# A change to a kernel

A Trainium2 kernel in raw Bass. Each change is traced through the code before it is run; then its result is given, and at the end why.

## The inputs

From the reference program:

~~~python
kernel_name = 'mk_adaln_ffn_d2_seqx_r8_3b3c16'
~~~

The reference program's inputs, by name, type and shape:

~~~text
x: float32 [32, 32, 256]
itok_B_0_7: int32 [32]
L0_cond_weights: float32 [8, 32, 32]
L0_ffn_Wr: float32 [8, 256]
L0_ffn_Wg: float32 [8, 176, 256]
L0_ffn_Wu: float32 [8, 176, 256]
L0_ffn_Wd: float32 [8, 256, 176]
L1_cond_Wg: float32 [256, 1024]
L1_cond_Wu: float32 [256, 1024]
L1_cond_Wd: float32 [1024, 256]
L1_cond_Ag: float32 [8, 256, 16]
L1_cond_Bg: float32 [8, 16, 1024]
L1_cond_Au: float32 [8, 256, 16]
L1_cond_Bu: float32 [8, 16, 1024]
L1_cond_Ad: float32 [8, 1024, 16]
L1_cond_Bd: float32 [8, 16, 256]
L1_ffn_router_w: float32 [16, 256]
L1_ffn_w_gate: float32 [16, 256, 176]
L1_ffn_w_up: float32 [16, 256, 176]
L1_ffn_w_down: float32 [16, 176, 256]
L1_ffn_sh_gate: float32 [256, 704]
L1_ffn_sh_up: float32 [256, 704]
L1_ffn_sh_down: float32 [704, 256]
L1_ffn_sh_gate_w: float32 [256, 1]
~~~

## The kernel

This version passes the check below. Parts that the changes do not touch are left out, as marked.

~~~python
from contextlib import ExitStack
import numpy as np
import concourse.bass as bass
from concourse import mybir
F32 = mybir.dt.float32
F32R = mybir.dt.float32r
BF16 = mybir.dt.bfloat16
I32 = mybir.dt.int32
U32 = mybir.dt.uint32
ALU = mybir.AluOpType
ACT = mybir.ActivationFunctionType
AX_X = mybir.AxisListType.X
P = 128
H = 256
KH = H // P
B, S = 32, 32
N = B * S
NT = N // P
HALF = N // 2
BG = P // S
SUBJ = 8
# ... lines 22 to 24 left out
CAP = max(1, int(1.25 * (N * 2 / E0)))
# ... lines 26 to 29 left out
L0, COND, SH = 0, 1, 2
# ... lines 31 to 33 left out
SLOT_TILES = N * K1 // P + E1 - 1
# ... lines 35 to 38 left out
GU_N = 2 * I_EXP
SLOT_COLS = SLOT_TILES + SLOT_TILES % 2
ROUTE_N = 2 * SLOT_COLS
NA = 4
OH_HALF = K1 // 2
# ... lines 44 to 47 left out
WMAX = max(WIDTH.values())
# ... lines 49 to 52 left out
SM_SPLIT = SM_BD + H
SM_R0 = 0
SM_R1 = SM_R0 + KH * E0
R_N = SM_R1 + KH * LOGIT1
WD_CUT = -(-K1 * NT * (SLOT_COLS + ROUTE_N) // (4 * H))
WD_EXPERTS = ((WD_CUT, E1), (0, WD_CUT))
X_TOK_AT = 6 * 2 * H
CS_ID, CS_TRI, CS_N = 0, P, 2 * P
# ... lines 61 to 67 stand in the diff
CT_TOK = CT_TILE + SLOT_COLS
CT_DUMP = CT_TOK + NT * K1
CT_P1 = CT_DUMP + SLOT_TILES
CT_N = CT_P1 + 1
W1_PIECES = NC[COND]
# ... lines 73 to 75 left out
def build(nc, d):
    with ExitStack() as ctx:
        def sb(name, shape, dt=F32):
            return ctx.enter_context(nc.sbuf_tensor(name, shape, dt))
        def sem(name):
            return ctx.enter_context(nc.semaphore(name))
        cst = sb("cst", [P, CS_N])
        cst0 = sb("cst0", [P, CI_N])
        idx_i = sb("idx_i", [P, B], I32)
        idx_f = sb("idx_f", [P, B])
        tri = sb("tri", [P, P], BF16)
        ones = sb("ones", [P, P], BF16)
        cst1 = sb("cst1", [P, CT_N])
        def sb_under(name, shape, dt):
            with nc.sbuf_tensor(name, shape, dt) as store:
# ... lines 91 to 93 left out
        w1_gu1 = sb("w1_gu1", [P, E1 * GU_N])
        oh_val_store = sb_under("oh_val_store", [P, K1 * NT * (SLOT_COLS + ROUTE_N)], BF16)
        lora_store = sb_under("lora_store", [P, E1 * 2 * H], F32R)
        w1_dn = sb("w1_dn", [P, E1 * 2 * H])
        def carve(store, sizes):
            at, parts_of = 0, []
            for n in sizes:
                parts_of.append(store[:, at:at + n])
                at += n
# ... lines 103 to 110 stand in the diff
        la_hi, small_hi, la_lo = carve(lora_store, [2 * N, SM_SPLIT, 2 * N])
        small_lo = lora_store[:, E1 * 2 * H - SM_SPLIT:]
        x_tok = x_tok.rearrange("p (t h) -> p t h", t=NT)
        la = la.rearrange("p (j n) -> p j n", j=2)
# ... lines 115 to 130 stand in the diff
        r_ex = sb("r_ex", [P, NT, E1 + 1 + K1])
        r_w = sb("r_w", [P, NT, K1])
        r_logit = sb("r_logit", [P, NT, LOGIT1])
        r_sum = sb("r_sum", [P, NT])
        r_rec = sb("r_rec", [P, NT])
# ... lines 136 to 144 left out
        sg_b = sb("sg_b", [P, N])
        multi = sb("multi", [P, NT, E1], BF16)
        r_cmp = sb("r_cmp", [P, E1, E1])
# ... lines 148 to 154 left out
        slot_i = sb("slot_i", [P, K1, NT], I32)
        place_i = sb("place_i", [P, 2, K1, NT], I32)
# ... lines 157 to 162 left out
        own = sb("own", [1, SLOT_TILES], I32)
        empty = sb("empty", [P, SLOT_TILES])
        choice = sb("choice", [P, SLOT_TILES], I32)
        y_row = sb("y_row", [P, SLOT_TILES])
        get_i = sb("get_i", [P, SLOT_TILES], I32)
        get = sb("get", [P, SLOT_TILES], I32)
        put = sb("put", [P, SLOT_TILES], U32)
        w_raw = [sb(f"w_raw{i}", [P, WMAX]) for i in range(2)]
        w_hi = [sb(f"w_hi{i}", [P, WMAX], F32R) for i in range(2)]
        w_lo = [sb(f"w_lo{i}", [P, WMAX], F32R) for i in range(2)]
        silu = [sb(f"silu{i}", [P, HALF]) for i in range(2)]
        hid = [sb(f"hid{i}", [P, HALF]) for i in range(2)]
        hid_hi = [sb(f"hid_hi{i}", [P, HALF], F32R) for i in range(2)]
        hid_lo = [sb(f"hid_lo{i}", [P, HALF], F32R) for i in range(2)]
        oh_row = oh_row_store[:].rearrange("p (r k t) -> p r k t", k=K1, t=NT)
        oh_tile, oh_val = carve(oh_val_store, [K1 * NT * SLOT_COLS, K1 * NT * ROUTE_N])
# ... lines 179 to 186 stand in the diff
        xgT_lo = [sb(f"xgT_lo{i}", [P, P], F32R) for i in range(2)]
        xgT_1 = [sb(f"xgT_1{i}", [P, P]) for i in range(2)]
        t_silu = [silu[i][:, 0:I_EXP] for i in range(2)]
        t_hid = [hid[i][:, 0:I_EXP] for i in range(2)]
        t_hidT = [sb(f"t_hidT{i}", [HALF_I, 2, P]) for i in range(2)]
        t_out = [w_raw[i][:, q * H:(q + 1) * H] for i, q in ((0, 1), (1, 0), (1, 1), (0, 0))]
        base = act_f[:].rearrange("p k n -> p (k n)").rearrange("p (t h) -> p t h", t=NT)
        late_f = xT[:].rearrange("p k n -> p (k n)")
        late_silu = [silu[0][:], silu[1][:], late_f[:, 0:HALF], late_f[:, HALF:2 * HALF]]
        late_hid = [hid[0][:], hid[1][:], late_f[:, 2 * HALF:3 * HALF], late_f[:, 3 * HALF:]]
        diags = w1_dn[:, 3 * K1 * H:3 * K1 * H + (NT - ON_PE) * K1 * P]
        own_cmp = act_f[0:1, 0, 0:SLOT_TILES * E1].rearrange("p (i e) -> p i e", e=E1)
        y_in = [v.rearrange("p (k h) -> p k h", k=K1) for v in carve(w1_gu1, [K1 * H] * 5) + carve(w1_dn, [K1 * H] * 3)]
        def bank(name):
            return ctx.enter_context(nc.psum_tensor(name, [P, 512], F32))
        Y = [[bank(f"y{m}{s}") for s in range(2)] for m in range(KH)]
# ... lines 203 to 208 stand in the diff
        xgT_ps = [GU[1][1][:, i * H:(i + 1) * H] for i in range(2)]
# ... lines 210 to 216 stand in the diff
        s_w1 = [sem(f"w1_split_landed{k}") for k in range(W1_PIECES)]
        s_w1g, s_w1d = sem("w1_whole_landed"), sem("w1_down_landed")
        s_w1h, s_w1l = sem("w1_hi_ready"), sem("w1_lo_ready")
        s_x2t, s_x2c, s_x2 = sem("x2_turned"), sem("x2_in_sbuf"), sem("x2_in_dram")
        s_ohs, s_slot, s_ids = sem("slot_onehots"), sem("slots_done"), sem("ids_ready")
# ... lines 222 to 232 left out
        s_out = sem("out_written")
        s_whi, s_whd = sem("w_hi_ready"), sem("w_hi_down_ready")
        s_wg, s_w = sem("w_gate_up_split"), sem("w_split")
        s_small = sem("small_split")
        s_g, s_u, s_d = sem("gate_done"), sem("up_done"), sem("down_done")
# ... lines 238 to 244 stand in the diff
        s_cb16 = sem("consts_ready")
        s_logit, s_lgc, s_rlg, s_exp = sem("logits_done"), sem("logits_read"), sem("shifted_ready"), sem("exp_done")
        s_oh, s_rank = sem("onehot_ready"), sem("rank_done")
        s_cmb, s_cmbT, s_cmbS = sem("comb_ready"), sem("combT_done"), sem("combT_split_in_sbuf")
        s_cmbF, s_sel, s_sprd, s_sprS = sem("combT_in_sbuf"), sem("sel_ready"), sem("comb_spread"), sem("comb_spread_sbuf")
# ... lines 250 to 255 left out
        sum_ps = [GU[0][0], GU[0][1], GU[1][0], GU[1][1]]
# ... lines 257 to 259 left out
        def half(s):
            return slice(s * HALF, (s + 1) * HALF)
# ... lines 262 to 265 left out
        def pair(st, n, s):
            return GU[s if st == L0 or isinstance(n, int) and n == 2 * C0[COND] + 1 else 0]
        def run_tiles(step):
            for i in range(SLOT_TILES):
                step(i, i % RING)
        def gu_cols(st):
            return slice(0, 2 * KIN[st] * P)
        def split_cols(q):
# ... lines 274 to 283 stand in the diff
        def tile(i):
            return bass.ds(i, 1)
        def isa(i, lo):
            return not isinstance(i, int) or i >= lo
# ... lines 288 to 290 left out
            for c in range(first, last):
                chunk(C0[st] + c, (C0[st] + c) % 2)
        def wait_pos(eng, s, v):
            if not isinstance(v, int) or v > 0:
# ... lines 295 to 303 stand in the diff
                wait_pos(sp, s_w, c - 1)
                sp.dma_start(w_raw[par][:, 0:WIDTH[st]], d["w"][st][bass.ds(c - C0[st], 1)]
                             .rearrange("a p n -> (a p) n")).then_inc(s_raw[par], 16)
            def raw_first(st):
                for c in range(C0[st], C0[st] + 2):
                    raw(st, c, c % 2)
            def combs(st, c, par):
                wait_pos(sp, s_h, 2 * c - 2)
                for e, a, b in comb_rows(c):
# ... lines 313 to 319 stand in the diff
            sp.dma_start(small, d["small"]).then_inc(s_in["small"], 16)
            for c in range(2, 4):
                raw(L0, c, c % 2)
            sp.dma_start(xT[:], d["xT"]).then_inc(s_in["xT"], 16)
            sp.wait_ge(s_cmbF, 2)
            sp.dma_start(d["scr"], combT[0:E0, :]).then_inc(s_scr, 16)
            sp.wait_ge(s_scr, 16)
# ... lines 327 to 333 left out
            sp.dma_start(cst1[:], d["cst1"]).then_inc(s_in["cst1"], 16)
            raw_first(COND)
            sp.wait_ge(s_h, 2 * NC[L0])
            def w1_piece(k):
                n = W1_EXP * GU_N
                sp.dma_start(w1_raw[:, k * n:(k + 1) * n], d["w1_gu"][:, k * n:(k + 1) * n]).then_inc(s_w1[k], 16)
                at = E1 * GU_N + k * n
                sp.dma_start(w1_gu1[:, k * n:(k + 1) * n], d["w1_gu"][:, at:at + n]).then_inc(s_w1g, 16)
# ... lines 342 to 351 left out
            sp.wait_ge(s_x2c, 4)
            sp.dma_start(d["x2"].rearrange("(t p) h -> p t h", p=P), x_tok[:]).then_inc(s_x2, 16)
            raw(SH, C0[SH] + 4, C0[SH] % 2)
            sp.wait_ge(s_bd, 2)
            sp.wait_ge(s_x2, 16)
            def w1_dn_piece(k):
                w = slice(*(e * 2 * H for e in WD_EXPERTS[k]))
                sp.dma_start(w1_dn[0:HALF_I, w], d["w1_dn"][:, w]).then_inc(s_w1d, 16)
            w1_dn_piece(0)
            sp.wait_ge(s_slot, 2)
            w1_dn_piece(1)
            c, par = C0[SH] + 5, (C0[SH] + 5) % 2
            sp.wait_ge(s_w, c - 1)
            for w in (tail_cols, dn_cols(SH)):
                sp.dma_start(w_raw[par][:, w], d["w"][SH][c - C0[SH], :, w]).then_inc(s_raw[par], 16)
            for j in range(RING):
                sp.wait_ge(s_y[j], 16 * len(range(j, SLOT_TILES, RING)))
            for t in range(NT):
                sp.dma_start(y_in[t], d["y_k"][0:N * K1].rearrange("(n k) h -> n k h", k=K1)[t * P:(t + 1) * P]
                             ).then_inc(s_fin[t], 16)
            for t in range(NT):
                sp.wait_ge(s_fadd[t], K1 + 1 if t < ON_PE else 2)
                sp.dma_start(d["out"][t * P:(t + 1) * P], base[:, t]).then_inc(s_out, 16)
# ... lines 375 to 383 stand in the diff
                    nc.gpsimd.tensor_tensor(w_lo[par][:, w], w_raw[par][:, w], w_hi[par][:, w].bitcast(F32),
                                            ALU.subtract).then_inc(split, 1)
            low(L0, 0, 0)
            low(L0, 1, 1)
            pool.wait_ge(s_in["small"], 16)
            nc.gpsimd.tensor_copy(small_hi[:], small).then_inc(s_small, 1)
            pool.wait_ge(s_small, 1)
            nc.gpsimd.tensor_tensor(small_lo[:], small, small_hi[:].bitcast(F32),
# ... lines 392 to 406 left out
            def gather(i, j):
                if i >= XG:
                    pool.wait_ge(t_xT, i - XG + 1)
                nc.gpsimd.indirect_dma_start(xg[j], None, d["x2"], bass.IndirectOffsetOnAxis(ap=get[:, i:i + 1], axis=0)
                                             ).then_inc(t_in[j], 16)
            def scatter(i, j):
                pool.wait_ge(t_put, i + 1)
                nc.gpsimd.indirect_dma_start(d["y_k"], bass.IndirectOffsetOnAxis(ap=put[:, i:i + 1], axis=0), t_out[j], None
# ... lines 415 to 426 left out
        def _(act):
            A = nc.scalar
            def round_gate_up(st, c, par):
# ... lines 430 to 432 left out
                A.activation(w_hi[par][:, w], w_raw[par][:, w], ACT.Copy).then_inc(s_whi, 1)
            def round_down(st, c, par):
                wait_pos(act, s_d, 2 * c - 2)
                w = dn_cols(st)
                A.activation(w_hi[par][:, w], w_raw[par][:, w], ACT.Copy).then_inc(s_whd, 1)
            def round_weights(st, c, par):
                round_gate_up(st, c, par)
                round_down(st, c, par)
# ... lines 441 to 452 left out
            def chunk_of(st, nxt=None):
                def chunk(c, par):
                    for s in range(2):
                        silu_of(st, 2 * c + s, s)
                        hid_high(st, 2 * c + s, s)
                        if s == (nxt == COND):
                            round_weights(st if nxt is None else nxt, c + 1, 1 - par)
                return chunk
            def units(st, first):
# ... lines 462 to 477 stand in the diff
                silu_of(L0, n, n % 2)
                if n == 1:
                    for s in range(2):
                        act.wait_ge(s_cmbS, s + 1)
# ... lines 482 to 492 left out
            for s in range(2):
                for m in range(KH):
                    act.wait_ge(s_x1, s * KH + m + 1)
                    A.activation(act_hi[:, m, half(s)], xT[:, m, half(s)], ACT.Copy).then_inc(s_acth, 1)
# ... lines 497 to 536 left out
            sized(round_weights, 1)
# ... lines 538 to 555 left out
            def step(i, j):
# ... lines 557 to 569 left out
                if isinstance(i, int) and i == 2:
# ... lines 571 to 573 left out
                    A.activation(w_hi[par][:, tail_cols], w_raw[par][:, tail_cols], ACT.Copy).then_inc(s_whi, 1)
            run_tiles(step)
            act.wait_ge(t_hd, SLOT_TILES)
            for u in range(4):
# ... lines 578 to 582 left out
                gate = GU[s][0][0:SH_TAIL if tail else P]
                A.activation(late_silu[u][rows(tail)], gate, ACT.Silu).then_inc(s_silu, 1)
                if u == 1:
                    act.wait_ge(t_dn, SLOT_TILES)
                    for t in range(ON_PE, NT):
                        for k in range(K1):
                            A.activation(diag(t, k), cst[:, CS_ID:CS_ID + P], ACT.Copy, scale=r_w[:, t, k:k + 1]).then_inc(s_diag, 1)
        @block.vector
        def _(dve):
            count = [0]
            def chain(ins):
                count[0] += 1
                ins.then_inc(s_chain, 1)
# ... lines 596 to 620 stand in the diff
            V.memset(ones[:], 1.0).then_inc(s_cb16, 1)
            dve.wait_ge(s_in["sel"], 16)
            V.tensor_copy(sel[0:CB_N], sel_raw[0:CB_N]).then_inc(s_sel, 1)
            def act_low(base, src):
                for s in range(2):
# ... lines 626 to 629 left out
            def shift(lg, ne):
                chain(V.reduce_max(r_max[:], lg, axis=AX_X))
                return V.tensor_tensor(r_lg[:, :, 0:ne], lg, r_max[:].unsqueeze(2).broadcast_to([P, NT, ne]),
                                       ALU.subtract)
            def softmax(ne, j):
                dve.wait_ge(s_exp, j)
                chain(V.reduce_sum(r_sum[:], r_ex[:, :, 0:ne], axis=AX_X))
                chain(V.reciprocal(r_rec[:], r_sum[:]))
                chain(V.tensor_tensor(r_gate[:, :, 0:ne], r_ex[:, :, 0:ne],
                                      r_rec[:].unsqueeze(2).broadcast_to([P, NT, ne]), ALU.mult))
# ... lines 640 to 649 left out
            def onehot(out, ne, k):
                iota = cst0[:, CI_IOTA:CI_IOTA + ne].unsqueeze(1).broadcast_to([P, NT, ne])
                return V.tensor_tensor(out[:, k, :, 0:ne], iota,
                                       r_idf[:, :, k].unsqueeze(2).broadcast_to([P, NT, ne]), ALU.is_equal)
# ... lines 654 to 657 left out
            def product(st, n, s, out, tail=False):
# ... lines 659 to 661 left out
                V.tensor_tensor(out[rows(tail)], silu[s][rows(tail)], up[rows(tail)], ALU.mult).then_inc(s_prod, 1)
            def weigh(st, c, par, s, src):
# ... lines 664 to 668 left out
                V.tensor_tensor(hid[s][:], src[:], comb_b[par][:, half(s)], ALU.mult).then_inc(s_h, 1)
# ... lines 670 to 674 left out
            def unit(st, c, par, s, tail=False):
                n = 2 * c + s
                product(st, n, s, prod[s] if st == L0 else hid[s], tail)
                if st == L0:
                    weigh(st, c, par, s, prod[s])
# ... lines 680 to 689 left out
            product(L0, 0, 0, prod[0])
# ... lines 691 to 693 left out
            for k in range(K0):
                ins = V.scalar_tensor_tensor(out=r_kept[:, k, :, 0:E0], in0=rank[:, k], scalar=float(CAP),
                                             in1=r_ohb[:, k], op0=ALU.is_le, op1=ALU.mult)
            chain(ins)
            for k in range(K0):
                ins = V.tensor_tensor(r_oh[:, k, :, 0:E0], r_kept[:, k, :, 0:E0],
                                      r_top[:, :, k].unsqueeze(2).broadcast_to([P, NT, E0]), ALU.mult)
# ... lines 701 to 706 left out
            product(L0, 1, 1, prod[1])
            product(L0, 2, 0, prod[2])
            product(L0, 3, 1, prod[3])
            for s in range(2):
                weigh(L0, 0, 0, s, prod[s])
# ... lines 712 to 714 left out
            for s in range(2):
                weigh(L0, 1, 1, s, prod[2 + s])
# ... lines 717 to 719 left out
            dve.wait_ge(s_in["xT"], 16)
            for s in range(2):
                dve.wait_ge(s_d, 2 * C0[COND] - 1 + s)
                for m in range(KH):
                    V.tensor_tensor(xT[:, m, half(s)], xT[:, m, half(s)], Y[m][s][:], ALU.add).then_inc(s_x1, 1)
                for m in range(KH):
                    dve.wait_ge(s_acth, 4 + s * KH + m + 1)
                    V.tensor_tensor(act_lo[:, m, half(s)], xT[:, m, half(s)], act_hi[:, m, half(s)].bitcast(F32),
                                    ALU.subtract).then_inc(s_actl, 1)
            dve.wait_ge(s_cb16, 3)
            def keep_adapter(j, s, ps):
                mask = lmask[:, s * B // 2:(s + 1) * B // 2].unsqueeze(2).broadcast_to([P, B // 2, S])
                V.tensor_tensor(la[:, j, half(s)].rearrange("p (b t) -> p b t", t=S),
                                ps[:].rearrange("p (b t) -> p b t", t=S), mask, ALU.mult).then_inc(s_lam, 1)
# ... lines 734 to 745 left out
            dve.wait_ge(s_in["cst1"], 16)
            V.tensor_copy(row_e[:], cst1[:, CT_ROW:CT_ROW + P].unsqueeze(2).broadcast_to([P, P, NT])).then_inc(s_ct, 1)
            V.tensor_copy(tile_e[:], cst1[:, CT_TILE:CT_TILE + SLOT_COLS].unsqueeze(2).broadcast_to([P, SLOT_COLS, NT])
                          ).then_inc(s_ct, 1)
            V.tensor_copy(planes[:].rearrange("p k t -> p (k t)"), cst1[:, CT_TOK:CT_TOK + NT * K1]).then_inc(s_ct, 1)
# ... lines 751 to 768 left out
            def weights_low(k, w, rounded, split):
# ... lines 770 to 772 left out
                V.tensor_tensor(w_lo[par][:, w], w_raw[par][:, w], w_hi[par][:, w].bitcast(F32),
# ... lines 774 to 788 left out
            dim = [P, K1, NT, E1]
            chain(V.tensor_tensor(r_oh[:], cst0[:, CI_IOTA:CI_IOTA + E1].unsqueeze(1).unsqueeze(1).broadcast_to(dim),
                                  r_idf[:, :, 0:K1].rearrange("p t k -> p k t").unsqueeze(3).broadcast_to(dim), ALU.is_equal))
# ... lines 792 to 794 left out
            V.tensor_tensor(r_lg[:, :, 0:E1], r_logit[:, :, 0:E1], peak.broadcast_to([P, NT, E1]), ALU.subtract)
            V.tensor_scalar(r_lg[:, :, E1], r_logit[:, :, E1], -1.0, None, ALU.mult)
            V.tensor_tensor(r_lg[:, :, E1 + 1:], r_top[:, :, 0:K1], peak.broadcast_to([P, NT, K1]),
# ... lines 798 to 800 left out
            dim = [P, E1, NT]
            chain(V.tensor_tensor(r_thr[:], count_ps.unsqueeze(2).broadcast_to(dim),
                                  cst1[:, CT_THR:CT_THR + NT].unsqueeze(1).broadcast_to(dim), ALU.is_gt))
            chain(V.reduce_sum(tiles[:], r_thr[:], axis=AX_X))
            chain(V.tensor_tensor(r_cmp[:], tiles[:].unsqueeze(1).broadcast_to([P, E1, E1]),
                                  cst1[:, CT_LT:CT_LT + E1 * E1].rearrange("p (e f) -> p e f", e=E1), ALU.mult))
            chain(V.reduce_sum(ahead[:], r_cmp[:], axis=AX_X))
            V.tensor_tensor(upto[:], ahead[:], tiles[:], ALU.add)
            chain(V.tensor_scalar(first[:], ahead[:], float(P), -1.0, ALU.mult, ALU.add))
            chain(V.tensor_tensor(slot[:], rank1_ps.rearrange("p (t e) -> p t e", t=NT),
                                  first[:].unsqueeze(1).broadcast_to([P, NT, E1]), ALU.add))
            shared_prod(0, 1)
            chain(V.tensor_tensor(r_kept[:].rearrange("p k t e -> p k (t e)"), r_oh[:].rearrange("p k t e -> p k (t e)"),
                                  slot[:].rearrange("p t e -> p (t e)").unsqueeze(1).broadcast_to([P, K1, NT * E1]),
                                  ALU.mult))
            shared_low(0, 1)
            chain(V.reduce_sum(slot_k[:], r_kept[:], axis=AX_X))
# ... lines 818 to 822 left out
            def slot_rows(h):
                ks, dim = slice(h * OH_HALF, (h + 1) * OH_HALF), [P, P, OH_HALF, NT]
                V.tensor_tensor(oh_row[:, :, ks], row_e[:].unsqueeze(2).broadcast_to(dim),
                                place[:, 0, ks].unsqueeze(1).broadcast_to(dim), ALU.is_equal)
            def slot_values(h):
                ks, dim = slice(h * OH_HALF, (h + 1) * OH_HALF), [P, SLOT_COLS, OH_HALF, NT]
                chain(V.tensor_tensor(oh_tile[:, :, ks], tile_e[:].unsqueeze(2).broadcast_to(dim),
                                      place[:, 1, ks].unsqueeze(1).broadcast_to(dim), ALU.is_equal))
                V.tensor_scalar(oh_val[:, 0, :, ks], oh_tile[:, :, ks], cst1[:, CT_P1:CT_P1 + 1], None, ALU.mult)
                V.tensor_tensor(oh_val[:, 1, :, ks], oh_tile[:, :, ks], planes[:, ks].unsqueeze(1).broadcast_to(dim),
                                ALU.mult).then_inc(s_ohs, 1)
# ... lines 834 to 843 left out
            chain(V.reduce_sum(r_sum[:], r_ex[:, :, 0:E1], axis=AX_X))
            V.reciprocal(sg[:], r_max[:]).then_inc(s_cmb, 1)
            chain(V.reciprocal(r_rec[:], r_sum[:]))
            chain(V.tensor_tensor(r_w[:], r_ex[:, :, E1 + 1:], r_rec[:].unsqueeze(2).broadcast_to([P, NT, K1]), ALU.mult))
            chain(V.reduce_sum(r_sum[:], r_w[:], axis=AX_X))
            chain(V.tensor_scalar(r_sum[:], r_sum[:], 1e-9, None, ALU.max))
            chain(V.reciprocal(r_rec[:], r_sum[:]))
            chain(V.tensor_tensor(r_w[:], r_w[:], r_rec[:].unsqueeze(2).broadcast_to([P, NT, K1]), ALU.mult))
            shared_prod(1, 1)
            dve.wait_ge(s_slot, 2)
            chain(V.reduce_sum(got[:], slot_ps.rearrange("p (j c) -> p c j", j=2)[:, 0:SLOT_TILES], axis=AX_X))
            chain(V.tensor_scalar(get_i[:], got[:], -1.0, 0.0, ALU.add, ALU.max))
            V.tensor_scalar(get[:], get_i[:], N - 1, None, ALU.bitwise_and).then_inc(t_get, 1)
            shared_low(1, 1)
            chain(V.scalar_tensor_tensor(out=empty[:], in0=got[:], scalar=0.0, in1=cst1[:, CT_DUMP:CT_DUMP + SLOT_TILES],
                                         op0=ALU.is_equal, op1=ALU.mult))
            chain(V.tensor_scalar(choice[:], get_i[:], N.bit_length() - 1, None, ALU.arith_shift_right))
            chain(V.scalar_tensor_tensor(out=y_row[:], in0=get[:], scalar=float(K1), in1=choice[:], op0=ALU.mult, op1=ALU.add))
            V.tensor_tensor(put[:], y_row[:], empty[:], ALU.add)
            gate_up_low(3)
            dim = [1, SLOT_TILES, E1]
            V.tensor_tensor(own_cmp, cst1[0:1, CT_TILE:CT_TILE + SLOT_TILES].unsqueeze(2).broadcast_to(dim),
                            upto[0:1, :].unsqueeze(1).broadcast_to(dim), ALU.is_ge).then_inc(s_own, 1)
            shared_prod(2, 0)
            dve.wait_ge(s_own, 1)
            chain(V.reduce_sum(own_f[:], own_cmp, axis=AX_X))
# ... lines 870 to 886 left out
            def gate_shared(s):
                dve.wait_ge(s_sgb, 2)
                dve.wait_ge(s_d, 2 * (C0[SH] + NA) - 1 + s)
                for m in range(KH):
                    V.tensor_tensor(gated[s][:, m], Y[m][s][:], sg_b[:, half(s)], ALU.mult).then_inc(s_gated, 1)
            def add_x1(s):
                dve.wait_ge(s_gated, KH * (s + 1))
                for m in range(KH):
                    V.tensor_tensor(xT[:, m, half(s)], xT[:, m, half(s)], gated[s][:, m], ALU.add).then_inc(s_res, 1)
            gate_shared(0)
            def hidden(i, par):
# ... lines 898 to 900 left out
                V.tensor_tensor(t_hid[par], t_silu[par], gu_ps[par][:, I_EXP:GU_N], ALU.mult).then_inc(t_hd, 1)
# ... lines 902 to 930 left out
            def late_product(u):
# ... lines 932 to 934 left out
                up = GU[s][0 if tail else 1]
                V.tensor_tensor(late_hid[u][rows(tail)], late_silu[u][rows(tail)], up[rows(tail)], ALU.mult).then_inc(s_prod, 1)
            def add_choice(t, k):
# ... lines 938 to 941 left out
                V.scalar_tensor_tensor(out=base[:, t], in0=y_in[t][:, k], scalar=r_w[:, t, k:k + 1], in1=base[:, t],
                                       op0=ALU.mult, op1=ALU.add).then_inc(s_fadd[t], 1)
# ... lines 944 to 947 left out
            def add_shared(t):
# ... lines 949 to 952 left out
                V.scalar_tensor_tensor(out=base[:, t], in0=Y[q // 2][s][:, (q % 2) * H:(q % 2 + 1) * H], scalar=sg[:, t:t + 1],
                                       in1=base[:, t], op0=ALU.mult, op1=ALU.add).then_inc(s_fadd[t], 1)
            dve.wait_ge(t_hT, SLOT_TILES)
            def add_sum(t):
                dve.wait_ge(s_ysum, t - ON_PE + 1)
                dve.wait_ge(s_fadd[t], 1)
                V.tensor_tensor(base[:, t], base[:, t], sum_ps[t - ON_PE][:, 0:H], ALU.add).then_inc(s_fadd[t], 1)
# ... lines 960 to 969 left out
        def _(pe):
            T = nc.tensor
            def mm3(out, w, x, start, stop):
                T.matmul(out, w[0], x[0], start=start, stop=False)
                T.matmul(out, w[0], x[1], start=False, stop=False)
                return T.matmul(out, w[1], x[0], start=False, stop=stop)
            def parts(t, *ix):
# ... lines 977 to 990 stand in the diff
                    if t % 4 == 0:
                        pe.wait_ge(s_actf, done + (t // 4 + 1) * KH)
                    for k in range(KH):
                        last = T.matmul(ps[:, t * ne:(t + 1) * ne], act_f[:, k, t * P:(t + 1) * P],
                                        routers[:, off + k * ne:off + (k + 1) * ne], start=k == 0, stop=k == KH - 1)
                last.then_inc(s_logit, 1)
            eye = cst[:, CS_ID:CS_ID + P]
            def comb_transposed():
                pe.wait_ge(s_cmb, 1)
                for t in range(NT):
                    ins = T.transpose(combT_ps[t // 4][0:CB_N, (t % 4) * P:(t % 4 + 1) * P], comb[:, t], eye)
                    if t % 4 == 3:
                        ins.then_inc(s_cmbT, 1)
            def comb_spread():
                pe.wait_ge(s_sel, 1)
                for c in range(SPREAD):
                    for s in range(2):
# ... lines 1008 to 1010 left out
                        T.matmul(Y[c][s][:], sel[0:CB_N, c * P:(c + 1) * P], combT_r[0:CB_N, half(s)], start=True,
                                 stop=True).then_inc(s_sprd, 1)
            def ranks():
# ... lines 1014 to 1017 left out
                T.matmul(rank_ps[:, 0:total], tri[:], oh, start=True, stop=False)
                for b in range(1, K0 * NT):
                    last = T.matmul(rank_ps[:, b * E0:total], ones[:], oh[:, 0:total - b * E0], start=False,
                                    stop=b == K0 * NT - 1)
                last.then_inc(s_rank, 1)
            def gate_up(st, c, par, s, lora=False, between=None, tail=False):
# ... lines 1024 to 1031 left out
                if tail:
                    for k in range(K):
                        last = mm3(GU[0][s][:], parts((w_hi[par], w_lo[par]), A, slice(k * P, (k + 1) * P)),
# ... lines 1035 to 1037 left out
                for j, done in ((0, s_g), (1, s_u)):
# ... lines 1039 to 1042 left out
                    for k in range(K):
# ... lines 1044 to 1047 left out
                        last = mm3(pair(st, n, s)[j][:], parts((w_hi[par], w_lo[par]), A, slice(off, off + P)),
                                   x, k == 0, k == K - 1)
                    last.then_inc(done, 1)
            def down(st, c, par, s, start=False, stop=False, tail=False):
# ... lines 1052 to 1057 left out
                for m in order:
# ... lines 1059 to 1062 left out
                    last = mm3((Y[m][s] if m < KH else HA[s])[:], parts((w_hi[par], w_lo[par]), rows(tail), slice(off, off + P)),
# ... lines 1064 to 1102 left out
            for s in range(2):
                for j in range(2):
                    for k in range(KH):
# ... lines 1106 to 1108 left out
                        last = mm3(Y[j][s][:], parts(SMALL, A, slice(off, off + P)), parts(ACTV, A, k, half(s)),
# ... lines 1110 to 1118 left out
            for s in range(2):
                pe.wait_ge(s_lal, 4 + s + 1)
                for m in range(KH):
                    off = SM_BD + m * P
                    last = mm3(Y[m][s][:], parts(SMALL, A, slice(off, off + P)), parts(LA, A, 0, half(s)), False, True)
                last.then_inc(s_bd, 1)
            def ranks1():
# ... lines 1126 to 1128 left out
                T.matmul(rank1_ps, tri[:], oh, start=True, stop=False)
                for b in range(1, NT):
                    T.matmul(rank1_ps[:, b * E1:total], ones[:], oh[:, 0:total - b * E1], start=False,
                             stop=b == NT - 1)
                for b in range(NT):
                    last = T.matmul(count_ps, ones[:], oh[:, b * E1:(b + 1) * E1], start=b == 0, stop=b == NT - 1)
                last.then_inc(s_rank, 1)
            def spread_gate(s):
# ... lines 1137 to 1140 left out
                for t in range(NT // 2):
                    q = s * NT // 2 + t
                    last = T.matmul(turn_ps[:, t * P:(t + 1) * P], sg[:, q:q + 1].broadcast_to([P, P]), eye, start=True, stop=True)
                last.then_inc(s_sgp, 1)
            def slots(h):
                pe.wait_ge(s_ohs, h + 1)
                for k in range(h * OH_HALF, (h + 1) * OH_HALF):
                    for t in range(NT):
                        last = T.matmul(slot_ps, oh_row[:, :, k, t], oh_val[:, :, :, k, t], start=k == 0 and t == 0,
                                        stop=k == K1 - 1 and t == NT - 1)
                last.then_inc(s_slot, 1)
            def turn_x2(b):
                if b:
                    pe.wait_ge(s_x2c, b)
                for t in range(2 * b, 2 * b + 2):
                    for m in range(KH):
                        last = T.transpose(turn_ps[:, (t % 2) * H + m * P:(t % 2) * H + (m + 1) * P],
                                           act_f[:, m, t * P:(t + 1) * P], eye)
                last.then_inc(s_x2t, 1)
            def turn_in(i, j):
# ... lines 1161 to 1165 left out
                for k in range(KH):
                    last = T.transpose(xgT_ps[par][:, k * P:(k + 1) * P], xg[j][:, k * P:(k + 1) * P], eye)
# ... lines 1168 to 1201 left out
            def tile_gate_up(i, par, e):
# ... lines 1203 to 1205 left out
                w_hi, w_lo = (w[:, bass.ds(e * GU_N, GU_N)] for w in (w1_hi, w1_lo))
                T.matmul(gu_ps[par], xgT_hi[par][:], w_hi, start=True, stop=False)
                T.matmul(gu_ps[par], xgT_hi[par][:], w_lo, start=False, stop=False)
                pe.wait_ge(t_xTs, i + 1)
                T.matmul(gu_ps[par], xgT_1[par][:], w1_gu1[:, bass.ds(e * GU_N, GU_N)], start=False, stop=False)
                pe.wait_ge(t_xl, i + 1)
                T.matmul(gu_ps[par], xgT_lo[par][:], w_hi, start=False, stop=True).then_inc(t_gu, 1)
            def turn_hidden(i, par):
# ... lines 1214 to 1216 left out
                for k in range(2):
                    last = T.transpose(hidT_ps[par][:, k * P:(k + 1) * P], t_hid[par][:, k * HALF_I:(k + 1) * HALF_I], eye)
                last.then_inc(t_hT, 1)
            def tile_down(i, par, e):
# ... lines 1221 to 1223 left out
                for k in range(2):
                    last = T.matmul(out_ps[par], t_hidT[par][:, k], w1_dn[0:HALF_I, bass.ds((e * 2 + k) * H, H)],
# ... lines 1226 to 1229 left out
            def turn_base(s):
                pe.wait_ge(s_res, KH * (s + 1))
                for t in range(4):
                    for m in range(KH):
                        last = T.transpose(Y[t // 2][s][:, (t % 2) * H + m * P:(t % 2) * H + (m + 1) * P],
                                           xT[:, m, (4 * s + t) * P:(4 * s + t + 1) * P], eye)
# ... lines 1236 to 1270 left out
            def late_gate_up(s):
                k4 = c + NA
                pe.wait_ge(s_wg, k4 + 1)
                for j, done in ((0, s_g), (1, s_u)):
                    for k in range(KH):
                        off = (j * KH + k) * P
                        ins = mm3(GU[s][j][:], parts((w_hi[k4 % 2], w_lo[k4 % 2]), A, slice(off, off + P)),
                                  parts(ACTV, A, k, half(s)), k == 0, k == KH - 1)
                    ins.then_inc(done, 1)
            def late_tail(s):
# ... lines 1281 to 1283 left out
                for k in range(KH):
                    ins = mm3(GU[s][0][:], parts((w_hi[k5 % 2], w_lo[k5 % 2]), A, slice(k * P, (k + 1) * P)),
                              parts(ACTV, A, k, half(s)), k == 0, k == KH - 1)
                ins.then_inc(s_u, 1)
            def late_down(q, s, tail):
                par, u = (c + q) % 2, 2 * (q - NA) + s
                pe.wait_ge(s_prod, 2 * (c + NA) + u + 1)
                for t in range(NT // 2):
                    ins = T.matmul(Y[t // 2][s][:, (t % 2) * H:(t % 2 + 1) * H],
                                   late_hid[u][rows(tail), t * P:(t + 1) * P], w_raw[par][rows(tail), dn_cols(SH)],
# ... lines 1294 to 1305 left out
            for t in range(ON_PE, NT):
                pe.wait_ge(s_diag, (t - ON_PE + 1) * K1)
                pe.wait_ge(s_fin[t], 16)
                for k in range(K1):
                    ins = T.matmul(sum_ps[t - ON_PE][:, 0:H], diag(t, k), y_in[t][:, k], start=k == 0, stop=k == K1 - 1)
                ins.then_inc(s_ysum, 1)
def chunks(gate, up, down):
    k, i = gate.shape
    n = i // P
    def cols(w):
        return w.reshape(k // P, P, n, P).transpose(2, 1, 0, 3).reshape(n, P, k)
    return np.ascontiguousarray(np.concatenate([cols(gate), cols(up), down.reshape(n, P, -1)], axis=2))
def on_partitions(w):
    return w.reshape(KH, P, -1).transpose(1, 0, 2)
def kernel(**inputs):
    import concourse.bacc as bacc
    from concourse.bass_utils import run_bass_kernel_spmd as run
    a = {k: np.asarray(v) for k, v in inputs.items()}
    x = a["x"].reshape(N, H)
    flat = lambda w: w.transpose(1, 0, 2).reshape(w.shape[1], -1)
    w0 = chunks(a["L0_ffn_Wg"].reshape(-1, H).T, a["L0_ffn_Wu"].reshape(-1, H).T,
                a["L0_ffn_Wd"].transpose(0, 2, 1).reshape(-1, H))
    lo_b = lambda w: w.reshape(SUBJ * RANK, -1)
    wc = chunks(np.concatenate([a["L1_cond_Wg"], lo_b(a["L1_cond_Bg"])]),
                np.concatenate([a["L1_cond_Wu"], lo_b(a["L1_cond_Bu"])]),
                np.concatenate([a["L1_cond_Wd"], flat(a["L1_cond_Ad"])], axis=1))
# ... lines 1332 to 1334 left out
    rest = np.zeros((1, P, WIDTH[SH]), np.float32)
    rest[0, :, 0:KH * P] = on_partitions(np.concatenate([sh[0][:, full:], sh[1][:, full:]], axis=1)).reshape(P, -1)
    rest[0, P - SH_TAIL:, 2 * KH * P:] = sh[2][full:]
    ws = np.concatenate([ws, rest])
    w1_gu = np.concatenate([a["L1_ffn_w_gate"], a["L1_ffn_w_up"]], axis=2)
    w1_gu = w1_gu.reshape(E1, KH, P, GU_N).transpose(2, 1, 0, 3).reshape(P, -1)
    w1_dn = a["L1_ffn_w_down"].reshape(E1, 2, HALF_I, H).transpose(2, 0, 1, 3).reshape(HALF_I, -1)
    la = np.stack([on_partitions(flat(a["L1_cond_Ag"])), on_partitions(flat(a["L1_cond_Au"]))], axis=2)
    small = np.concatenate([
        la.reshape(P, -1), lo_b(a["L1_cond_Bd"])], axis=1)
    routers = np.concatenate([
        on_partitions(a["L0_ffn_Wr"].T).reshape(P, -1),
        on_partitions(np.concatenate([a["L1_ffn_router_w"].T, a["L1_ffn_sh_gate_w"], np.zeros((H, 1), np.float32)],
                                     axis=1)).reshape(P, -1)], axis=1)
    cst = np.zeros((P, CS_N), np.float32)
    cst[:, CS_ID:CS_ID + P] = np.eye(P)
    cst[:, CS_TRI:CS_TRI + P] = np.triu(np.ones((P, P)))
    cst0 = np.zeros((P, CI_N), np.float32)
# ... lines 1353 to 1358 stand in the diff
    cst1[:, CT_ROW:CT_ROW + P] = np.arange(P)
    cst1[:, CT_TILE:CT_TILE + SLOT_COLS] = np.arange(SLOT_COLS)
    cst1[:, CT_TOK:CT_TOK + NT * K1] = P * np.arange(NT * K1)
    cst1[:, CT_P1] = np.arange(P) + 1
    cst1[:, CT_DUMP:CT_DUMP + SLOT_TILES] = N * K1 + np.arange(P)[:, None] + P * (np.arange(SLOT_TILES) % RING)
    sel = np.zeros((CB_N, SPREAD * P), np.float32)
    for r in range(SPREAD * P):
# ... lines 1366 to 1373 stand in the diff
    arrays = {k: np.ascontiguousarray(v) for k, v in arrays.items()}
    nc = bacc.Bacc("TRN2", target_bir_lowering=False, num_devices=1)
    d = {k: nc.dram_tensor("in_" + k, v.shape, mybir.dt.from_np(v.dtype), kind="ExternalInput").ap()
         for k, v in arrays.items()}
    d["w"] = {L0: d["w0"], COND: d["wc"], SH: d["ws"]}
    d["scr"] = nc.dram_tensor("scr", (E0, N), F32, kind="Internal").ap()
    d["x2"] = nc.dram_tensor("x2", (N, H), F32, kind="Internal").ap()
    d["y_k"] = nc.dram_tensor("y_k", (N * K1 + RING * P, H), F32, kind="Internal").ap()
    d["out"] = nc.dram_tensor("out", (N, H), F32, kind="ExternalOutput").ap()
    build(nc, d)
    r = run(nc, [{"in_" + k: v for k, v in arrays.items()}], core_ids=[0])
    return r.results[0]["out"].reshape(B, S, H)
~~~

## The check

Each version is built for the chip and then run in the instruction-level simulator with its race detector on. The run must end, and the outputs must be finite and agree with the reference within bounds. A version can fail by a data race, a semaphore race, a deadlock, NaN or inf, wrong values, a read of memory that it has not written, or a refusal by the build. The simulator fills memory that was never written with NaN and refuses most reads of bytes that still belong to an earlier tile. The race detector takes semaphore waits and drains, with what follows from them, as order. Queue order serves between TensorE's matmuls and transposes, except in the row-tile case below; on another engine it does not order a compute instruction's write after an earlier compute instruction's read, whatever the distance. It also counts as data races, when nothing orders them, two engines on one PSUM bank and 32-partition quadrant, reads included; two matmuls from different row tiles of one tiling mode into one bank and quadrant; and two Pool instructions in which different Q7 cores both read or both write the same 16 partitions, the cores being counted from each operand's start partition. A wait on an engine's compute instruction covers its earlier compute instructions. Most reads of SBUF or PSUM bytes last written under another tensor's name are refused, padding included.

## Change 1, to the kernel above

~~~diff
--- before.py
+++ after.py
@@ -61,7 +61,10 @@
 CB_F, CB_HI, CB_LO, CB_N = 0, E0, 2 * E0, 3 * E0
 SPREAD = 2
 CI_IOTA, CI_BLK, CI_AD = 0, E1, E1 + BG
-CI_N = CI_AD + 4
+CI_SUB = CI_AD + 1
+CI_EYE = CI_AD + 4
+CI_W = CI_EYE + S
+CI_N = CI_W + 2 * S
 CT_LT, CT_THR = 0, E1 * E1
 CT_ROW = CT_THR + NT
 CT_TILE = CT_ROW + P
@@ -103,8 +106,8 @@
             return parts_of
         comb_b0, comb_b1, combT, small, sel_raw = carve(w1_raw, [N, N, N, SM_SPLIT, SPREAD * P])
         _, sel, combT_r = carve(w1_lo, [3 * N + SM_SPLIT + SPREAD * P, SPREAD * P, N])
-        wsel8, wblk, *prod = carve(w1_gu1, [NT * S * SUBJ, NT * P] + [HALF] * 4)
-        wsel8 = wsel8.rearrange("p (t d j) -> p t d j", t=NT, d=S)
+        pick, wblk, *prod = carve(w1_gu1, [2 * N, NT * P] + [HALF] * 4)
+        pick = pick.rearrange("p (q b c) -> p q b c", q=2, c=S)
         wblk = wblk.rearrange("p (t b d) -> p t b d", t=NT, b=BG)
         comb_b = [comb_b0, comb_b1]
         x_tok, la = carve(w1_dn[:, X_TOK_AT:], [NT * H, 2 * N])
@@ -115,16 +118,12 @@
         w1_hi = sb("w1_hi", [P, E1 * GU_N], F32R)
         la_hi, la_lo = (v.rearrange("p (j n) -> p j n", j=2) for v in (la_hi, la_lo))
         routers = sb("routers", [P, R_N])
-        wsub = sb("wsub", [P, SUBJ, S])
         xT = sb("xT", [P, KH, N])
         oh_row_store = sb_under("oh_row_store", [P, K1 * NT * P], BF16)
         act_f = sb("act_f", [P, KH, N])
         act_hi = sb("act_hi", [P, KH, N], F32R)
         act_lo = sb("act_lo", [P, KH, N], F32R)
-        idx_ti = sb("idx_ti", [P, NT], I32)
-        idx_t = sb("idx_t", [P, NT])
-        subj_oh = sb("subj_oh", [P, NT, SUBJ])
-        wsel = sb("wsel", [P, NT, S])
+        subj = sb("subj", [P, 2, B])
         lmask = sb("lmask", [P, B])
         r_max = sb("r_max", [P, NT])
         r_lg = sb("r_lg", [P, NT, E1 + 1 + K1])
@@ -179,8 +178,8 @@
         oh_tile = oh_tile.rearrange("p (c k t) -> p c k t", k=K1, t=NT)
         oh_val = oh_val.rearrange("p (j c k t) -> p j c k t", j=2, k=K1, t=NT)
         wide = slice(WIDTH[SH], WIDTH[SH] + H)
-        xg = carve(sb("xg", [P, 2 * H]), [H] * 2) + [w[i][:, wide] for w in (w_raw, w_hi, w_lo) for i in range(2)]
-        xg += [wsel[:].rearrange("p t d -> p (t d)"), wsub[:].rearrange("p s d -> p (s d)"), r_cmp[:].rearrange("p e f -> p (e f)")]
+        xg = carve(sb("xg", [P, 4 * H]), [H] * 4) + [w[i][:, wide] for w in (w_raw, w_hi, w_lo) for i in range(2)]
+        xg += [r_cmp[:].rearrange("p e f -> p (e f)")]
         xg += carve(r_oh[:].rearrange("p k t e -> p (k t e)"), [H] * 2) + carve(r_kept[:].rearrange("p k t e -> p (k t e)"), [H] * 2)
         xg = [v.bitcast(F32) for v in xg] + [row_e[:, 0:P // 2].rearrange("p r t -> p (r t)").bitcast(F32)]
         xgT_hi = [sb(f"xgT_hi{i}", [P, P], F32R) for i in range(2)]
@@ -203,6 +202,7 @@
         GU = [[bank(f"gu{s}{j}") for j in range(2)] for s in range(2)]
         HA = GU[1]
         logit_ps, rank_ps, combT_ps = GU[1][0], Y[0][1], Y[1]
+        pick_ps = [b[:, 0:2 * S].rearrange("p (t d) -> p t d", t=2) for pair_of in GU for b in pair_of]
         ROUTE, turn_ps = GU[1]
         at = np.cumsum([0, NT * LOGIT1, NT * E1, E1, ROUTE_N])
         logit1_ps, rank1_ps, count_ps, slot_ps = (ROUTE[:, a:b] for a, b in zip(at[:-1].tolist(), at[1:].tolist()))
@@ -210,7 +210,7 @@
         gu_ps = [GU[0][i][:, 0:GU_N] for i in range(2)]
         hidT_ps = [GU[1][0][0:HALF_I, i * H:(i + 1) * H] for i in range(2)]
         out_ps = [Y[0][i][:, 0:H] for i in range(2)]
-        s_in = {k: sem("in_" + k) for k in ("cst", "idx", "small", "wsub", "xtok0", "xtok1", "xT", "cst0", "cst1", "routers", "idx_t", "sel")}
+        s_in = {k: sem("in_" + k) for k in ("cst", "idx", "small", "xtok0", "xtok1", "xT", "cst0", "cst1", "routers", "sel")}
         s_raw = [sem(f"raw_landed{i}") for i in range(2)]
         s_comb = [sem(f"comb_landed{i}") for i in range(2)]
         s_scr = sem("scratch_written")
@@ -238,7 +238,7 @@
         s_silu, s_prod, s_h = sem("silu_done"), sem("prod_done"), sem("hid_done")
         s_hh, s_hl = sem("hid_hi_done"), sem("hid_lo_done")
         s_chain = sem("dve_chain")
-        s_soh, s_ws8 = sem("subjects_ready"), sem("half_selected")
+        s_soh, s_pick, s_ws8 = sem("subjects_ready"), sem("rows_to_pick_ready"), sem("subject_weights_picked")
         s_blk, s_xc = sem("wblk_ready"), sem("cond0_done")
         s_x1 = sem("x1_ready")
         s_actf, s_acth, s_actl = sem("act_f_ready"), sem("act_hi_ready"), sem("act_lo_ready")
@@ -274,10 +274,6 @@
             return slice(q * SPLIT_EXP * GU_N, (q + 1) * SPLIT_EXP * GU_N)
         def dn_cols(st):
             return slice(2 * KIN[st] * P, WIDTH[st])
-        def select_subject(eng, t):
-            dim = [P, t.stop - t.start, S, SUBJ]
-            return eng.tensor_tensor(wsel8[:, t], wsub[:].rearrange("p s d -> p d s").unsqueeze(1).broadcast_to(dim),
-                                     subj_oh[:, t].unsqueeze(2).broadcast_to(dim), ALU.mult)
         tail_cols = slice(0, KH * P)
         def rows(tail):
             return slice(SH_TAIL if tail else 0, P)
@@ -295,9 +291,8 @@
                 eng.wait_ge(s, v)
         @block.sync
         def _(sp):
-            sp.dma_start(idx_ti[:], d["idx_t"]).then_inc(s_in["idx_t"], 16)
+            sp.dma_start(idx_i[:], d["idx"].broadcast_to([P, B])).then_inc(s_in["idx"], 16)
             sp.dma_start(cst0[:], d["cst0"]).then_inc(s_in["cst0"], 16)
-            sp.dma_start(wsub[:], d["wsub"]).then_inc(s_in["wsub"], 16)
             sp.dma_start(x_tok[:, 0:NT // 2], d["x_tok"][:, 0:NT // 2]).then_inc(s_in["xtok0"], 16)
             sp.dma_start(x_tok[:, NT // 2:], d["x_tok"][:, NT // 2:]).then_inc(s_in["xtok1"], 16)
             def raw(st, c, par):
@@ -313,7 +308,6 @@
                     sp.dma_start(comb_b[par][a:b], d["scr"][e:e + 1, :].unsqueeze(1).broadcast_to([1, b - a, N])
                                  ).then_inc(s_comb[par], 16)
             raw_first(L0)
-            sp.dma_start(idx_i[:], d["idx"].broadcast_to([P, B])).then_inc(s_in["idx"], 16)
             sp.dma_start(cst[:], d["cst"]).then_inc(s_in["cst"], 16)
             sp.dma_start(routers[:], d["routers"]).then_inc(s_in["routers"], 16)
             sp.dma_start(sel_raw[0:CB_N], d["sel"]).then_inc(s_in["sel"], 16)
@@ -375,9 +369,6 @@
             sp.wait_ge(s_out, 16 * NT)
         @block.gpsimd
         def _(pool):
-            pool.wait_ge(s_in["wsub"], 16)
-            pool.wait_ge(s_soh, 1)
-            select_subject(nc.gpsimd, slice(NT // 2, NT)).then_inc(s_ws8, 1)
             def low(st, c, par):
                 for rounded, split, w in ((s_whi, s_wg, gu_cols(st)), (s_whd, s_w, dn_cols(st))):
                     pool.wait_ge(rounded, c + 1)
@@ -462,16 +453,17 @@
                 run_chunks(st, first, NC[st] - 1, chunk_of(st))
                 c = C0[st] + NC[st] - 1
                 chunk_of(st, st + 1)(c, c % 2)
-            round_weights(L0, 0, 0)
-            round_weights(L0, 1, 1)
             for s in range(2):
                 act.wait_ge(s_xc, s + 1)
                 for m in range(KH):
                     A.activation(act_f[:, m, half(s)], Y[m][s][:], ACT.Copy).then_inc(s_actf, 1)
+                if s == 0:
+                    round_weights(L0, 0, 0)
             for s in range(2):
                 for m in range(KH):
                     act.wait_ge(s_actf, s * KH + m + 1)
                     A.activation(act_hi[:, m, half(s)], act_f[:, m, half(s)], ACT.Copy).then_inc(s_acth, 1)
+            round_weights(L0, 1, 1)
             act.wait_ge(s_rlg, 1)
             A.activation(r_ex[:, :, 0:E0], r_lg[:, :, 0:E0], ACT.Exp).then_inc(s_exp, 1)
             for n in range(4):
@@ -596,25 +588,29 @@
                 dve.wait_ge(s_chain, count[0])
             V = nc.vector
             blkm = cst0[:, CI_BLK:CI_BLK + BG]
-            dve.wait_ge(s_in["idx_t"], 16)
-            chain(V.tensor_copy(idx_t[:], idx_ti[:]))
-            dve.wait_ge(s_in["cst0"], 16)
-            V.tensor_tensor(subj_oh[:], cst0[:, CI_IOTA:CI_IOTA + SUBJ].unsqueeze(1).broadcast_to([P, NT, SUBJ]),
-                            idx_t[:].unsqueeze(2).broadcast_to([P, NT, SUBJ]), ALU.is_equal).then_inc(s_soh, 1)
-            dve.wait_ge(s_soh, 1)
-            dve.wait_ge(s_in["wsub"], 16)
-            for q in range(4):
-                t = slice(q * NT // 4, (q + 1) * NT // 4)
-                if q < 2:
-                    chain(select_subject(V, t))
-                else:
-                    dve.wait_ge(s_ws8, 1)
-                chain(V.reduce_sum(wsel[:, t], wsel8[:, t], axis=AX_X))
-                dim = [P, NT // 4, BG, S]
-                V.tensor_tensor(wblk[:, t], wsel[:, t].unsqueeze(2).broadcast_to(dim),
-                                blkm.unsqueeze(1).unsqueeze(3).broadcast_to(dim), ALU.mult).then_inc(s_blk, 1)
             dve.wait_ge(s_in["idx"], 16)
             chain(V.tensor_copy(idx_f[:], idx_i[:]))
+            dve.wait_ge(s_in["cst0"], 16)
+            for q in range(2):
+                V.tensor_scalar(subj[:, q], idx_f[:], cst0[:, CI_SUB + q:CI_SUB + q + 1], None, ALU.is_equal).then_inc(s_soh, 1)
+            dve.wait_ge(s_soh, 2)
+            def rows_to_pick(g):
+                b, dim = slice(2 * BG * g, 2 * BG * (g + 1)), [P, 2, 2 * BG, S]
+                V.tensor_tensor(pick[:, :, b], subj[:, :, b].unsqueeze(3).broadcast_to(dim),
+                                cst0[:, CI_EYE:CI_EYE + S].unsqueeze(1).unsqueeze(1).broadcast_to(dim), ALU.mult).then_inc(s_pick, 1)
+            def on_blocks(g):
+                dve.wait_ge(s_ws8, g + 1)
+                t, dim = slice(2 * g, 2 * g + 2), [P, 2, BG, S]
+                V.tensor_tensor(wblk[:, t], pick_ps[g].unsqueeze(2).broadcast_to(dim),
+                                blkm.unsqueeze(1).unsqueeze(3).broadcast_to(dim), ALU.mult).then_inc(s_blk, 1)
+            rows_to_pick(0)
+            rows_to_pick(1)
+            on_blocks(0)
+            rows_to_pick(2)
+            on_blocks(1)
+            rows_to_pick(3)
+            on_blocks(2)
+            on_blocks(3)
             V.tensor_scalar(lmask[:], idx_f[:], cst0[:, CI_AD:CI_AD + 1], None, ALU.is_equal).then_inc(s_cb16, 1)
             dve.wait_ge(s_in["cst"], 16)
             V.tensor_copy(tri[:], cst[:, CS_TRI:CS_TRI + P]).then_inc(s_cb16, 1)
@@ -977,14 +973,33 @@
                 return tuple(a[ix] for a in t)
             ACTV, SMALL, LA = (act_hi, act_lo), (small_hi, small_lo), (la_hi, la_lo)
             A = slice(None)
-            for s in range(2):
-                pe.wait_ge(s_in[f"xtok{s}"], 16)
-                for t in range(s * NT // 2, (s + 1) * NT // 2):
-                    pe.wait_ge(s_blk, t // 2 + 1)
+            def pick_weights(g):
+                pe.wait_ge(s_pick, g + 1)
+                for t in range(2 * g, 2 * g + 2):
+                    for q in range(2):
+                        last = T.matmul(pick_ps[g][:, t - 2 * g], pick[:, q, t * BG:(t + 1) * BG].rearrange("p b c -> p (b c)"),
+                                        cst0[:, CI_W + q * S:CI_W + (q + 1) * S], start=q == 0, stop=q == 1)
+                last.then_inc(s_ws8, 1)
+            def condition(g):
+                s = g // 2
+                if g % 2 == 0:
+                    pe.wait_ge(s_in[f"xtok{s}"], 16)
+                pe.wait_ge(s_blk, g + 1)
+                for t in range(2 * g, 2 * g + 2):
                     for m in range(KH):
                         last = T.matmul(Y[m][s][:, (t % 4) * P:(t % 4 + 1) * P], x_tok[:, t, m * P:(m + 1) * P],
                                         wblk[:, t].rearrange("p b d -> p (b d)"), start=True, stop=True)
-                last.then_inc(s_xc, 1)
+                if g % 2:
+                    last.then_inc(s_xc, 1)
+            pe.wait_ge(s_in["cst0"], 16)
+            pick_weights(0)
+            pick_weights(1)
+            condition(0)
+            pick_weights(2)
+            condition(1)
+            pick_weights(3)
+            condition(2)
+            condition(3)
             def logits(ps, done, off, ne):
                 pe.wait_ge(s_in["routers"], 16)
                 for t in range(NT):
@@ -1353,6 +1368,10 @@
     cst0[:, CI_IOTA:CI_IOTA + E1] = np.arange(E1)
     cst0[np.arange(P), CI_BLK + np.arange(P) // S] = 1
     cst0[:, CI_AD] = np.arange(P) // RANK
+    for q in range(2):
+        cst0[:, CI_SUB + q] = np.arange(P) // S + q * SUBJ // 2
+    cst0[np.arange(P), CI_EYE + np.arange(P) % S] = 1
+    cst0[:, CI_W:CI_W + 2 * S] = a["L0_cond_weights"].reshape(2, P, S).transpose(1, 0, 2).reshape(P, 2 * S)
     cst1 = np.zeros((P, CT_N), np.float32)
     cst1[:, CT_LT:CT_LT + E1 * E1] = np.tril(np.ones((E1, E1)), -1).reshape(-1)
     cst1[:, CT_THR:CT_THR + NT] = P * np.arange(NT)
@@ -1366,8 +1385,7 @@
         sel[[CB_HI + r // I_EXP, CB_LO + r // I_EXP], r] = 1
     arrays = {
         "sel": sel, "cst0": cst0, "cst1": cst1, "w1_gu": w1_gu, "w1_dn": w1_dn, "cst": cst, "idx": a["itok_B_0_7"].reshape(1, B),
-        "idx_t": np.repeat(a["itok_B_0_7"].reshape(NT, BG), S, axis=1).T, "small": small, "routers": routers,
-        "wsub": np.tile(a["L0_cond_weights"].transpose(1, 0, 2), (BG, 1, 1)),
+        "small": small, "routers": routers,
         "x_tok": x.reshape(NT, P, H).transpose(1, 0, 2), "xT": on_partitions(x.T), "w0": w0, "wc": wc,
         "ws": ws,
     }
~~~

### Trace

1. The hunks, in order.
- Constants: `CI_SUB = CI_AD + 1`, `CI_EYE = CI_AD + 4`, `CI_W = CI_EYE + 32`, `CI_N = CI_W + 64`; `cst0` widens by 96 columns.
- Carve of `w1_gu1`: `wsel8` (8·32·8 = 2048) becomes `pick` (2N = 2048), viewed [P, 2, 32, 32].
- `wsub`, `idx_ti`, `idx_t`, `subj_oh`, `wsel` go; `subj` [P, 2, 32] comes.
- `xg` grows to 4H; the `wsel` and `wsub` entries leave the list.
- `pick_ps[0..3]`: columns 0:64 of GU[0][0], GU[0][1], GU[1][0], GU[1][1].
- Semaphores: `s_pick` added; `in_wsub`, `in_idx_t` removed.
- `select_subject` removed.
- SP: the `idx_i` load moves first; the `idx_t` and `wsub` loads go.
- Pool: two waits and `select_subject` go.
- ACT: `round_weights(L0, 0, 0)` moves after the s = 0 copies, `round_weights(L0, 1, 1)` after the `act_hi` copies.
- DVE: `subj`, `rows_to_pick`, `on_blocks`.
- PE: `pick_weights`, `condition`.
- Host: new `cst0` columns; two arrays removed.

2. Layout and space. `CI_SUB` uses CI_AD+1 and CI_AD+2, below `CI_EYE`, so no columns overlap. `wblk` and `prod` keep their offsets, since `pick` has the size of `wsel8`. The `xg` list had 2 + 6 + 3 entries before the `r_oh` part and now has 4 + 6 + 1, so its length is unchanged. Bytes per partition added: `xg` 2048, `cst0` 384, `subj` 256, total 2688. Removed: `wsub` 1024, `wsel` 1024, `subj_oh` 256, `idx_ti` and `idx_t` 64, total 2368. Growth is 320 bytes. The new `xg` slots are written by the gather before `turn_in` reads them, and they alias nothing.

3. Values. Write partition p = (g', i), with g' = p // 32 and i = p % 32. `subj[p, q, b]` is 1 when idx[b] == g' + q·8//2 = g' + 4q. `pick[p, q, b, c] = subj · (i == c)`. The weights reshaped to (2, P, S) and transposed give `cst0[p, CI_W + 32q + d] = W[4q + g', i, d]`. The matmul takes lhsT [128, 4·32] over batches 4t..4t+3 and rhs [128, 32], summed over q. The result is out[(b, c), d] = W[idx[4t + b], c, d]. The old `wsub[p, s, d]` was W[s, p % 32, d], selected by idx[4t + p // 32], which is the same element. Each sum has one nonzero product with factor 1.0. `rows_to_pick(g)` covers batches 8g..8g+7, and `pick_weights(g)` reads t = 2g, 2g+1, which is batches 8g..8g+7. The ranges match for g = 0 (0:8) through g = 3 (24:32).

4. Written bits. In one bank, t = 2g writes columns 0:32 with start, then accumulates. Then t = 2g+1 starts on columns 32:64. The Trainium skill, "PSUM — Partial Sum Buffer", says a first matmul clears bits and not data over the bank, and warns about two groups open at once. Here the first group has finished before the second starts, so its data stays readable. The operands are fp32 in SBUF with 128 partitions, `(b c)` is contiguous, and `on_blocks` has one PSUM input. All are legal.

5. Counts and deadlock. DVE order: pick0, pick1, blocks0 (s_ws8 ≥ 1), pick2, blocks1 (≥ 2), pick3, blocks2 (≥ 3), blocks3 (≥ 4). PE order: pw0 (s_pick ≥ 1), pw1 (≥ 2), cond0 (s_blk ≥ 1), pw2 (s_pick ≥ 3), cond1 (s_blk ≥ 2), pw3 (s_pick ≥ 4), cond2, cond3. pw2 needs pick2, which follows blocks0, which needs only pw0. pw3 needs pick3, which follows blocks1, which needs only pw1. There is no cycle. `s_blk` still ends at 4 and `s_xc` at 2 (g = 1, 3). Each of these semaphores has a single incrementing engine. The `subj` reads follow `dve.wait_ge(s_soh, 2)`, `idx_f` is chained, and `cst0` is waited on by both DVE and PE.

6. Bank conflicts in the prologue. `on_blocks(g)` reads only bank g, after s_ws8 ≥ g+1. PE's concurrent writes go to other `pick_ps` banks or to Y. `condition` writes Y[m][0] for g = 0, 1 and Y[m][1] for g = 2, 3, with `(t % 4)` columns as before. ACT reads Y[m][0] after s_xc ≥ 1, while PE writes only GU[1][1] and Y[m][1].

7. Could later PE writes into GU race with DVE's reads of `pick_ps`? `logit_ps` is GU[1][0], and layer 0 `gate_up` uses all four banks. The last read is `on_blocks(3)`, whose increment brings s_blk to 4. `condition(3)` runs `pe.wait_ge(s_blk, 4)`, and every later PE instruction follows that wait. A wait on a DVE instruction covers its earlier ones, so all four reads are ordered before any overwrite.

8. Later writers of the `pick` bytes. The PE reads of `pick` are new; before, DVE read these bytes. SP overwrites `w1_gu1` in `w1_piece` after `sp.wait_ge(s_h, 2 * NC[L0])`. That DVE increment follows `on_blocks(3)`'s wait on s_ws8 ≥ 4, which is attached to the last `pick_weights` matmul, so the reads are complete by then. The name is `w1_gu1` for both writer and reader.

9. Removed waits. Pool lost `in_wsub` and `s_soh`, the latter implying `cst0` had landed. Its next work is `low`, which waits on `s_whi`/`s_whd`, and then the `small` split, which waits on `in_small`. Pool lines 392 to 406 are left out.

10. ACT reorder: is there a cycle? ACT now waits on s_xc ≥ 1 first, rounds chunk 0, waits on s_xc ≥ 2, copies, then rounds chunk 1, then waits on `s_rlg`. PE reaches both `s_xc` increments with no wait on ACT, and SP issues both `x_tok` loads and `raw_first(L0)` without blocking (`wait_pos` of −1 and 0). `round_down` waits on s_d ≥ −2 and 0, both skipped. SP blocks at `raw(L0, 2, 0)` on s_w ≥ 1 and at `raw(L0, 3, 1)` on s_w ≥ 2, after `cst`, `routers`, `sel` and `small` are issued. s_w ≥ 2 needs `low(L0, 1, 1)`, which needs the chunk 1 rounding, which needs only s_actf and the raw load. That completes before ACT's wait on `s_rlg`. The waits inside `round_gate_up` (lines 430 to 432) are left out.

11. ACT reorder: does any reader lose its cover? The order of `s_whi` and `s_whd` increments is still chunk 0, then chunk 1. A PE wait on `s_actf` or `s_acth` formerly implied that both roundings were done. The printed consumers use the explicit counts: `low` waits on `rounded ≥ c + 1`, and `late_gate_up` waits on `s_wg`. The waits of `gate_up` (lines 1024 to 1031) and `down` are left out. By the time DVE produces the first `hid`, ACT's silu has followed both roundings. `gate_up` of chunk 0 also reads `w_lo[0]`, which Pool writes only after the rounding, and no ACT activation count ever covered that Pool write. The moved instructions touch `w_raw`/`w_hi`, and their neighbours touch `act_f`/`act_hi`, so they are disjoint.

12. Forecast. No printed line shows a fault. The riskiest new access is DVE's read of the four GU banks ahead of their reuse by `logits` and `gate_up`, and `pe.wait_ge(s_blk, g + 1)` at g = 3 closes it. The remaining risk lies in the omitted waits and in 320 more bytes of SBUF, where the total cannot be formed. The version should pass.

Verdict before the run: it passes the check (chance of passing: 85 in 100).

### Result

The version passed the check. It also gave the right result on a Trainium2 chip.

## Why change 1 passed

A near version failed with a data race:

~~~text
PsumBankConflict: PSUM bank conflict (core 0): DVE READ(gu00) and the earlier PE WRITE(gu00) both use PSUM bank 4, partitions 0-31, and nothing orders them: the earlier instruction is PE instruction #8 and engine DVE is only synchronized with PE instructions through #4.
Prior Instruction I-2714 :  PE Matmult out=[dt.float32@gu00_set+96:[[512, 128], [1, 32]]] in=[dt.float32@cst0_set+88:[[120, 128], [1, 32]], dt.float32@w1_gu1_set+1408:[[5632, 128], [1, 128]]] start_tensor_calc=False stop_tensor_calc=True tile_size=(128, 128) tile_position=(0, 0)  update:S[subject_weights_picked]++1
[cut]
~~~

From that version to this one:

~~~diff
--- before.py
+++ after.py
@@ -203,5 +203,5 @@
         HA = GU[1]
         logit_ps, rank_ps, combT_ps = GU[1][0], Y[0][1], Y[1]
-        pick_ps = GU[0][0][:, 0:NT * S].rearrange("p (t d) -> p t d", t=NT)
+        pick_ps = [b[:, 0:2 * S].rearrange("p (t d) -> p t d", t=2) for pair_of in GU for b in pair_of]
         ROUTE, turn_ps = GU[1]
         at = np.cumsum([0, NT * LOGIT1, NT * E1, E1, ROUTE_N])
@@ -602,5 +602,5 @@
                 dve.wait_ge(s_ws8, g + 1)
                 t, dim = slice(2 * g, 2 * g + 2), [P, 2, BG, S]
-                V.tensor_tensor(wblk[:, t], pick_ps[:, t].unsqueeze(2).broadcast_to(dim),
+                V.tensor_tensor(wblk[:, t], pick_ps[g].unsqueeze(2).broadcast_to(dim),
                                 blkm.unsqueeze(1).unsqueeze(3).broadcast_to(dim), ALU.mult).then_inc(s_blk, 1)
             rows_to_pick(0)
@@ -978,5 +978,5 @@
                 for t in range(2 * g, 2 * g + 2):
                     for q in range(2):
-                        last = T.matmul(pick_ps[:, t], pick[:, q, t * BG:(t + 1) * BG].rearrange("p b c -> p (b c)"),
+                        last = T.matmul(pick_ps[g][:, t - 2 * g], pick[:, q, t * BG:(t + 1) * BG].rearrange("p b c -> p (b c)"),
                                         cst0[:, CI_W + q * S:CI_W + (q + 1) * S], start=q == 0, stop=q == 1)
                 last.then_inc(s_ws8, 1)
~~~

The change holds because each of the four groups gets its own PSUM bank: `pick_ps = [b[:, 0:2 * S]... for pair_of in GU for b in pair_of]`. PE runs ahead of DVE: `pick_weights(1)` waits only on `s_pick` ≥ 2, while `on_blocks(0)` waits only on `s_ws8` ≥ 1.

The near version had `pick_ps = GU[0][0][:, 0:NT * S]`, all eight tiles in `gu00`. Each group is 2 × 2 = 4 matmuls, so `s_ws8` ≥ 1 covers PE through #4, as the message says. Instruction #8, I-2714, writes `gu00_set+96`, which is t = 3 (3 × 32), the last matmul of `pick_weights(1)`. The reader is `on_blocks(0)`, since `on_blocks(1)` waits on `s_ws8` ≥ 2 and so covers #8. It reads columns 0:64, disjoint from 96:128.

The rule is in the message and in the Trainium skill, "PSUM — Partial Sum Buffer": two engines on one bank and quadrant collide even at different addresses, and on trn2 this raises an error and can corrupt the read. With `pick_ps[g][:, t - 2 * g]` written and `pick_ps[g]` read, DVE reads `gu00` while PE writes `gu01`. Later reuse of these banks, `logit_ps` among them, comes after `pe.wait_ge(s_blk, g + 1)` at g = 3, which covers all four DVE reads.

The trace in hindsight. The forecast was right. Step 6 decided it: `on_blocks(g)` reads bank g alone, after `s_ws8` ≥ g + 1, while PE writes other banks. Step 7 closed the later reuse of GU. Steps 9, 10 and 11 rested on left-out lines: Pool's later block and the waits of `round_gate_up`, `gate_up` and `down`. The pass settles those for the race detector, and the build settles the 320 bytes of SBUF growth. Step 12 named DVE's read of the GU banks ahead of their later reuse as the riskiest access, whereas the near version broke on the overlap treated in step 6.

To carry over. When PE writes group g + 1 of a small PSUM result while DVE reads group g behind a per-group semaphore, check that the groups lie in different banks or quadrants, since disjoint columns of one bank still collide. Also find the wait that orders the last such read before the banks are reused.
